# A change to a kernel

A Trainium2 kernel in raw Bass. Each change is traced through the code before it is run; then its result is given, and at the end why.

## The inputs

From the reference program:

~~~python
kernel_name = 'mk_gnn_ffn_d2_gnn_r8_9b8a14'
~~~

The reference program's inputs, by name, type and shape:

~~~text
x: float32 [1250, 512]
src: int32 [40000]
dst: int32 [40000]
L0_gnn_Ws_self: float32 [3, 512, 512]
L0_gnn_Ws_neigh: float32 [3, 512, 512]
L0_gnn_bs: float32 [3, 512]
L0_ffn_gate_w: float32 [16, 512]
L0_ffn_expert_bias: float32 [16]
L0_ffn_shared_gate_up: float32 [1024, 512]
L0_ffn_shared_down: float32 [512, 512]
L0_ffn_expert_gate_up: float32 [16, 1024, 512]
L0_ffn_expert_down: float32 [16, 512, 512]
L1_gnn_norm1_g: float32 [512]
L1_gnn_norm1_b: float32 [512]
L1_gnn_norm2_g: float32 [512]
L1_gnn_norm2_b: float32 [512]
L1_gnn_W_conv: float32 [512, 512]
L1_gnn_b_conv: float32 [512]
L1_gnn_Wq: float32 [512, 512]
L1_gnn_Wk: float32 [512, 512]
L1_gnn_Wv: float32 [512, 512]
L1_gnn_Wo: float32 [512, 512]
L1_gnn_proj: float32 [256, 64]
L1_ffn_input_patterns: float32 [256, 512]
L1_ffn_process_input_weights: float32 [1024, 256]
L1_ffn_process_values: float32 [1024, 256]
L1_ffn_output_input_weights: float32 [256, 256]
L1_ffn_output_patterns: float32 [256, 512]
~~~

## The kernel

This version passes the check below. Parts that the changes do not touch are left out, as marked.

~~~python
from contextlib import ExitStack
import concourse.bass as bass
import concourse.mybir as mybir
F32 = mybir.dt.float32
F32R = mybir.dt.float32r
BF16 = mybir.dt.bfloat16
FP16 = mybir.dt.float16
I32 = mybir.dt.int32
U32 = mybir.dt.uint32
ALU = mybir.AluOpType
ACT = mybir.ActivationFunctionType
AX = mybir.AxisListType
N_TOK, D = 1250, 512
TP = 125
NT = N_TOK // TP
KD = D // 128
# ... lines 17 to 43 left out
HEADS, DH, M_FEAT, N_DENSE = 8, 64, 256, 256
DENSE_TILES = -(-N_DENSE // TP)
# ... lines 46 to 55 left out
    def up(self):
        self.n += 1
        return 1
def build(nc, a):
    with ExitStack() as ctx:
        def sb(name, shape, dt=F32):
            return ctx.enter_context(nc.sbuf_tensor("sb_" + name, shape, dt))[:]
        def sem(name):
            return ctx.enter_context(nc.semaphore(name))
# ... lines 65 to 68 left out
        x_res = sb("x_res", [TP, NT, D])
        A_ROW = 1260
        a_reg = sb("a_reg", [128, NT * A_ROW])
        adj = a_reg[0:TP].rearrange("p (s n) -> p s n", s=NT)
        adj_hi = a_reg[0:TP].bitcast(BF16).rearrange("p (s n h) -> p s n h", s=NT, h=2)[:, :, :, 1]
        htok, htok_r = sb_twice("htok", [TP, NT, D])
# ... lines 75 to 79 left out
        w_reg, w_reg_r = sb_twice("w_reg", [128, 2, 6 * 1024])
        w_conv_flat = w_conv.rearrange("p k n -> p (k n)")
        blk = sb("blk", [128, 3584])
        ident = sb("ident", [128, 128])
        inv_deg = sb("inv_deg", [TP, NT])
        stats = sb("stats", [TP, NT, 6])
        whole_f = stats.rearrange("p t s -> p (t s)")[:, 0:N_EXP]
        mv = sb("mv", [TP, NT, 2])
        rstd = sb("rstd", [TP, NT])
        eps = sb("eps", [128, 1])
# ... lines 90 to 110 left out
        before = sb("before", [TP, TP], BF16)
# ... lines 112 to 119 left out
        psum = ctx.enter_context(nc.psum_tensor("psum", [128, 8, 512], F32))
# ... lines 121 to 197 left out
        tab_i = blk[0:1, 3230:3230 + TAB].bitcast(I32)
        shared_steps = [(o, w, f) for o, w in TOK_CHUNKS for f in range(KD)]
        xg = blk[:, 0:512]
        xgT = blk[:, 512:1024].rearrange("p (k n) -> p k n", k=KD)
        hid = blk[:, 1024:1536]
        hidT = blk[:, 1536:2048].rearrange("p (k n) -> p k n", k=KD)
        silg = blk[:, 2048:2560].rearrange("p (h n) -> p h n", h=2)
        y_blk = blk[:, 2560:3072]
        idx_all = blk[:, 3072:3072 + UNITS - PER_BLOCK + 1].bitcast(I32)
        idx = blk[:, 3228:3229].bitcast(I32)
        LAST_SLOT = 2
        a_slots = (1, 0)
        def expert_slot(slot):
            return w_reg[:, slot, :] if slot < LAST_SLOT else hT_conv[:, 0:6 * 1024]
        def expert_views(slot):
            w = expert_slot(slot)
            return (w[:, 0:W_UP].rearrange("p (k n) -> p k n", k=KD),
                    w[:, W_UP:].rearrange("p (k n) -> p k n", k=KD))
# ... lines 216 to 226 stand in the diff
        qf = w_reg[:, 0, 4096:5120].rearrange("p (r t m) -> p r t m", r=2, t=2)
        kf = w_reg[:, 0, 5120:6144].rearrange("p (r t m) -> p r t m", r=2, t=2)
        qfT = w_reg[:, 1, 1040:1552].rearrange("p (m n) -> p m n", m=2)
        conv_lo_rows = [w_reg_r[0:TP, 1, 1552 + i * D:1552 + (i + 1) * D] for i in range(NT - 2)] + [
            sil_r.rearrange("p h n -> p (h n)")[0:TP, 0:D], z_last]
        conv_ring = [hT_conv_r[0:TP, n * HALF_T * TP:(n + 1) * HALF_T * TP] for n in range(4)]
        v_ext = w_reg[:, 1, 0:1040].rearrange("p (t h d) -> p t h d", t=2, h=HEADS)
        attnT = w_reg[:, 0, 4096:6096].rearrange("p (k n) -> p k n", k=KD)
        sq = [w_reg[:, 1, 2576 + n * 1024:3600 + n * 1024].rearrange("p (f n) -> p f n", f=KD) for n in range(2)]
        h_attn = w_reg[0:TP, 0, 2048:4096].rearrange("p (t d) -> p t d", d=D)
        diag = s3[:, 0:32].rearrange("p (q t h) -> p q t h", q=2, t=2)
        k_max = s3[:, 32:40]
        k_max8, k_diag = s3[0:HEADS, 40:41], s3[0:HEADS, 41:49]
        ones8 = s3[0:HEADS, 49:177]
        k_bias = s3[:, 180:196].rearrange("p (t h) -> p t h", t=2)
        q_max = s3[:, 196:212].rearrange("p (t h) -> p t h", t=2)
        q_bias = s3[:, 212:228].rearrange("p (t h) -> p t h", t=2)
        rden = s3[:, 228:244].rearrange("p (t h) -> p t h", t=2)
# ... lines 245 to 251 stand in the diff
        w_pv = w_conv_flat.rearrange("p (k n) -> p k n", n=D_PV)
        w_oi_flat = z_reg[:, 2500:3012]
        w_oi_r = w_oi_flat.rearrange("p (k n) -> p k n", k=2)
        w_pi = w_reg[:, 0, 2048:4096].rearrange("p (k n) -> p k n", k=2)
        w_ip = w_reg[:, 0, 4096:5120].rearrange("p (k n) -> p k n", k=KD)
        w_op = w_reg[:, 0, 5120:6144].rearrange("p (k n) -> p k n", k=2)
        actsT = z_reg[:, 0:2 * N_TOK].rearrange("p (k n) -> p k n", k=2)
        acts = a_reg[0:TP, 0:NT * N_PROC].rearrange("p (t n) -> p t n", n=N_PROC)
        wexp = [a_reg[0:TP, 10240:11264], a_reg[0:TP, 11264:12288], htok_flat[:, 4096:5120]]
# ... lines 261 to 268 left out
        ch = blk[0:TP, 0:400]
# ... lines 270 to 275 left out
        bad_i = blk[0:1, 400:400 + NT].bitcast(I32)
        ones_col = blk[0:TP, 420:421]
        top_s = blk[0:TP, 424:432]
        ld_edges, ld_x, ld_w0, ld_w1, ld_router = (sem("ld_" + n) for n in ("edges", "x", "w0", "w1", "router"))
        ld_shared_up, ld_shared_down = (sem("ld_shared_" + n) for n in ("up", "down"))
        ld_up = [sem(f"ld_slot{n}_up") for n in range(3)]
        ld_down = [sem(f"ld_slot{n}_down") for n in range(3)]
        ld_wconv, ld_qkv, ld_wo, ld_proj, ld_norms, ld_last, ld_values = (
            sem("ld_" + n) for n in ("wconv", "qkv", "wo", "proj", "norms", "last", "values"))
        rows_stored = [sem(f"rows_stored{n}") for n in range(4)]
        list_zeroed, outs_filled, list_scattered = (sem(n) for n in ("list_zeroed", "outs_filled", "list_scattered"))
        ld_take = [sem(f"ld_take{r}") for r in range(NT)]
        out_stored = sem("out_stored")
        v_own, g_own = (sem(n) for n in ("vector_own", "pool_own"))
        edge_pool, edge_vec, dst_turned, runs_spread = (
            sem(n) for n in ("edge_pool", "edge_vec", "dst_turned", "runs_spread"))
        IDENT, IOTAS, WIN_IOTA, TURNS, A_ZERO = 2, 4, 5, 7, 8
        CONSTS, DST_F, NEG_LO, KEY0, REACH, KEY = 5, 6, 7, 8, 11, 13
        lo_squared, lo_ready, hot_ready, adj_mm, adj_added = (
            sem(n) for n in ("lo_squared", "lo_ready", "hot_ready", "adj_mm", "adj_added"))
        adj_whole, above_seen, flag_mm, flag_ready = (
            sem(n) for n in ("adj_whole", "above_seen", "flag_mm", "flag_ready"))
        deg_mm, deg_in, deg_turned, self_in, bias_added = (
            sem(n) for n in ("deg_mm", "deg_in", "deg_turned", "self_in", "bias_added"))
        ln_moments, ln_std, ln_out = (sem(n) for n in ("ln_moments", "ln_std", "ln_out"))
        turned, hT_in = sem("turned"), sem("hT_in")
        z_mm, z_hi, z_lo = (sem(n) for n in ("z_mm", "z_hi", "z_lo"))
        counts_in, half_mm = (sem(n) for n in ("counts_in", "half_mm"))
        self_mm, neigh_mm, self_added, node_sum, x_gnn = (
            sem(n) for n in ("self_mm", "neigh_mm", "self_added", "node_sum", "x_gnn"))
        route_pool, route_pe, route_act, route_vec = (sem("route_" + n) for n in ("pool", "pe", "act", "vec"))
# ... lines 307 to 310 left out
        gate_mm, up_mm, sil_ready, hid_s_ready, down_mm, x_shared = (
            sem(n) for n in ("gate_mm", "up_mm", "sil_ready", "hid_s_ready", "down_mm", "x_shared"))
        s_pass, s_idx, s_col, s_row, s_out = (
            sem(n) for n in ("gather_may_go", "idx_in", "idx_column", "rows_in", "block_out"))
        s_xt, s_xe, s_gu, s_sil, s_hid, s_ht, s_he, s_dn, s_y = (sem(n) for n in (
            "x_turned", "x_copied", "gate_up", "silu", "hidden", "hid_turned", "hid_copied", "down", "block_y"))
        slot_free, stored, experts_over, take_added = (
            sem(n) for n in ("slot_free", "blocks_stored", "experts_over", "take_added"))
        qkv_mm, qk_in, v_in, sq_ready = (sem(n) for n in ("qkv_mm", "qk_in", "v_in", "sq_ready"))
        prep_pe, prep_vec, bn_var, bn_std, xn_ready = (
            sem(n) for n in ("prep_pe", "prep_vec", "bn_var", "bn_std", "xn_ready"))
        XN_COEF = KD + 1
        DIAG_MM, KM_MM, KMAX_TURNED, K_BIAS_MM = 1, 9, 10, 11
        MEAN_W, HALF, V_ONES, DIAG, KM_READ, K_MAX8, K_DIAG, K_BIAS = 1, 4, 5, 6, 14, 15, 17, 19
        head_pe, head_vec, head_act = (sem("head_" + n) for n in ("pe", "vec", "act"))
# ... lines 326 to 336 stand in the diff
            sem(n) for n in ("thr_guess", "thr_refined", "thr_final", "counted_a", "counted_b", "counted_c"))
        neg_ready, bad_ready, bad_mm, bad_in, exp_ready = (
            sem(n) for n in ("neg_ready", "bad_ready", "bad_mm", "bad_in", "exp_ready"))
        weighed, w_inv_ready, w_turned, wT_in, agg_mm, agg_in = (
            sem(n) for n in ("weighed", "w_inv_ready", "w_turned", "wT_in", "agg_mm", "agg_in"))
# ... lines 342 to 347 stand in the diff
            return ins
        def tile(i):
            return slice(i * TP, (i + 1) * TP)
        def vec_moments(e, n, i):
            e.bn_stats(stats[:, i, :], x_res[:, i, :]).then_inc(v_own, v.up())
            e.wait_ge(v_own, v.n)
            e.bn_aggr(mv[:, i, :], stats[:, i, :]).then_inc(ln_moments, 1)
        def act_std(e, n, i):
            e.wait_ge(ln_moments, n * NT + i + 1)
            e.activation(rstd[:, i:i + 1], mv[:, i, 1:2], ACT.Sqrt, bias=eps[0:TP, :]).then_inc(ln_std, 1)
        def vec_rstd(e, n, i):
            e.wait_ge(ln_std, n * NT + i + 1)
            e.reciprocal(rstd[:, i:i + 1], rstd[:, i:i + 1]).then_inc(v_own, v.up())
            rstd_step[i] = v.n
        def vec_normed(e, n, i, out):
            e.wait_ge(v_own, rstd_step[i])
            e.tensor_scalar(out, x_res[:, i, :], mv[:, i, 0:1], rstd[:, i:i + 1],
                            ALU.subtract, ALU.mult).then_inc(ln_out, 1)
        def pe_turn(e, src, b):
            for k in range(KD):
                ins = e.transpose(psum[:, b, k * TP:(k + 1) * TP], src[:, k * 128:(k + 1) * 128], ident[0:TP, 0:TP])
            ins.then_inc(turned, 1)
        def act_turned(e, i, b, func=None):
            view = psum[:, b, 0:KD * TP].rearrange("p (k n) -> p k n", k=KD)
            if func is None:
                e.copy(hT[:, :, tile(i)], view).then_inc(hT_in, 1)
            else:
                e.activation(hT[:, :, tile(i)], view, func).then_inc(hT_in, 1)
# ... lines 376 to 386 left out
        def of_tiles(t, s, first=0, last=NT):
            return [first + t - s] if 0 <= t - s < last - first else []
        v, g_ = Count(), Count()
        rstd_step = {}
        Z_BEFORE, SUMS_IN_TURNS = 4, 6
# ... lines 392 to 429 left out
        def sync(e):
            e.dma_start(src_i, a["src"]).then_inc(ld_edges, 16)
            e.dma_start(dst_i, a["dst"]).then_inc(ld_edges, 16)
            e.dma_start(x_res[0:112], x_dram[0:112]).then_inc(ld_x, 16)
            e.dma_start(x_res[112:TP], x_dram[112:TP]).then_inc(ld_x, 16)
            e.dma_start(blk[0:TP, 0:N_GNN * D], a["L0_gnn_bs"].partition_broadcast(TP)).then_inc(ld_w0, 16)
            e.dma_start(w_flat[:, 0:2 * KD * D], a["w_gnn"][:, 0:2 * KD * D]).then_inc(ld_w0, 16)
            e.dma_start(w_flat[:, 2 * KD * D:], a["w_gnn"][:, 2 * KD * D:]).then_inc(ld_w1, 16)
            e.dma_start(gate_w.rearrange("p k n -> p (k n)"), a["L0_ffn_gate_w"]).then_inc(ld_router, 16)
            e.dma_start(bias16, a["L0_ffn_expert_bias"].partition_broadcast(TP)).then_inc(ld_router, 16)
            e.wait_ge(z_lo, 3 * NT)
            e.dma_start(w_reg[:, 0, 0:W_UP], a["w_shared"][:, 0:W_UP]).then_inc(ld_shared_up, 16)
            e.dma_start(w_reg[:, 0, W_UP:], a["w_shared"][:, W_UP:]).then_inc(ld_shared_down, 16)
            for i in range(NT):
                e.wait_ge(ln_out, NT + i + 1)
# ... lines 445 to 469 left out
            e.dma_start(w_reg[:, 1, :], a["w_qkv"]).then_inc(ld_qkv, 16)
# ... lines 471 to 473 left out
                e.dma_start(projT[h * 64:h * 64 + 64, :], a["projT"]).then_inc(ld_proj, 16)
            e.dma_start(n1[:, 0, :], a["L1_gnn_norm1_g"]).then_inc(ld_proj, 16)
            e.dma_start(n1[:, 1, :], a["L1_gnn_norm1_b"]).then_inc(ld_proj, 16)
# ... lines 477 to 485 stand in the diff
            e.wait_ge(neigh_mm, 4 * NT)
            e.dma_start(w_oi_flat, a["w_oi"]).then_inc(ld_values, 16)
            for i in range(NT):
                e.wait_ge(x_last, i + 1)
                e.dma_start(o_dram[i], x_res[:, i, :]).then_inc(out_stored, 16)
# ... lines 491 to 510 left out
        def gpsimd(e):
            e.memset(ident, 0.0).then_inc(edge_pool, 1)
# ... lines 513 to 524 left out
            e.memset(a_reg[:, A_ROW * NT // 2:], 0.0).then_inc(edge_pool, 1)
# ... lines 526 to 566 left out
            total = block_at(e, end)
            e.wait_ge(s_xt, total + 1)
            e.sem_inc(s_pass, 1)
            pool_gather(e, total, DUMMY, UNIT)
            e.wait_ge(stored, 1)
# ... lines 572 to 584 stand in the diff
                   allow_small_or_imprecise_dtypes=True).then_inc(chosen_pool, 1)
            for i in range(NT):
                e.wait_ge(thr_final, i + 1)
                if i >= 2:
# ... lines 589 to 593 left out
        def act_z_hi(e, l, i, b):
            e.wait_ge(z_mm, l * NT + i + 1)
            e.copy(z_hi_rows[i], psum[0:TP, b, :]).then_inc(z_hi, 1)
        def act_counts(e, l, i):
            for h in range(2):
                n = 2 * i + h
                before_it = n - (3 if l < N_GNN else 4)
                if before_it >= 0:
                    e.wait_ge(neigh_mm if before_it % 2 else half_mm, l * NT + before_it // 2 + 1)
                elif n == 0 and l > 0:
                    e.wait_ge(neigh_mm, l * NT)
                e.copy(counts_at(l, n), adj[:, h * HALF_T:(h + 1) * HALF_T, tile(i)]).then_inc(counts_in, 1)
        def act_self(e, i):
            e.wait_ge(self_mm, i + 1)
            e.copy(self_view(i), psum[0:TP, 5, 0:KD * TP].rearrange("p (k n) -> p k n", k=KD)).then_inc(self_in, 1)
            e.copy(self_tail[:, i, :], psum[0:TP, 5, KD * TP:D]).then_inc(self_in, 1)
# ... lines 610 to 615 left out
        def act_copy_rows(e, g):
            e.wait_ge(s_xt, g + 2)
            e.copy(xgT.rearrange("p k n -> p (k n)"), psum[:, 0, :]).then_inc(s_xe, 1)
        def act_block(e, g, unit):
# ... lines 620 to 625 left out
            e.copy(y_blk, psum[:, 5, :]).then_inc(s_y, 1)
            e.wait_ge(s_y, g + 2)
            e.dma_start(outs_dram[bass.ds(unit_of(e, unit) * UNIT, SLOTS), :], y_blk).then_inc(s_out, 16)
        def act_unit(e, g, unit):
# ... lines 630 to 634 left out
            e.copy(y_blk[:, 0:128], psum[:, 5, 0:128]).then_inc(s_y, 1)
# ... lines 636 to 644 left out
        def act_exp(e, i):
# ... lines 646 to 648 left out
            e.activation(wexp[i % 3], acts[:, i, :], ACT.Exp, bias=neg_max[:, i:i + 1]).then_inc(exp_ready, 1)
        def act_bad(e, i):
            e.wait_ge(bad_mm, i + 1)
            e.copy(bad_i[:, i:i + 1], psum[0:1, 0, 0:1]).then_inc(bad_in, 1)
        def act_count_below(e, i):
# ... lines 654 to 656 left out
            e.activation(junk[:, 0, :], below[:, i % 2, :], ACT.Identity, accum_out=cnt[:, i:i + 1]).then_inc(counted_c, 1)
        def act_projected(e, n):
            if n < 4:
                e.wait_ge(qkv_mm, n + 1)
                e.mul(qk[n // 2][:, 2 * (n % 2):2 * (n % 2) + 2, :].rearrange("p f n -> p (f n)"),
                      psum[:, n, :], scale).then_inc(qk_in, 1)
# ... lines 663 to 666 left out
        def act_head_features(e, h):
            r, bk, bq = h % 2, 2 * (h % 2), 2 * (h % 2) + 1
            e.wait_ge(head_pe, PER_HEAD_PE * h + K_MM)
            e.wait_ge(prep_vec, K_BIAS)
            if h >= 2:
                e.wait_ge(head_pe, PER_HEAD_PE * (h - 2) + KV_MM)
            for s in range(2):
                e.activation(kf[:, r, s, :], psum[:, bk, s * 256:(s + 1) * 256], ACT.Exp,
                             bias=k_bias[:, s, h:h + 1]).then_inc(head_act, 1)
# ... lines 676 to 678 left out
            for s in range(2):
                e.activation(qf[:, r, s, :], psum[:, bq, s * 256:(s + 1) * 256], ACT.Exp,
                             bias=q_bias[:, s, h:h + 1]).then_inc(head_act, 1)
# ... lines 682 to 686 left out
        def scalar(e):
            e.wait_ge(edge_vec, NEG_LO)
            e.wait_ge(edge_pool, IOTAS)
            for t in range(STEPS):
                if t < STATIC_RUNS:
                    if t >= 2:
                        e.wait_ge(lo_ready, t - 1)
                    for j in range(3):
                        c = RUN * t + j
                        e.activation(sq_lo[t % 2][:, j, :], neg_iota, ACT.Square, bias=neg_lo[:, c:c + 1],
                                     scale=-1.0).then_inc(lo_squared, 1)
                if 1 <= t <= STATIC_RUNS:
# ... lines 699 to 702 left out
                    e.activation(hot_lo[r % 2][:, 0:3, :], sq_lo[r % 2], ACT.Relu, bias=1.0,
                                 scale=-1.0).then_inc(lo_ready, 1)
# ... lines 705 to 722 left out
            for n, (o, w) in enumerate(TOK_CHUNKS):
                e.wait_ge(deg_mm, 1)
                e.copy(deg_row[:, o:o + w], psum[0:1, n, 0:w]).then_inc(deg_in, 1)
# ... lines 726 to 746 left out
            e.dma_start(outs_dram[FILL_FROM:, :].rearrange("(b p) d -> p b d", p=SLOTS),
                        zero_rows.unsqueeze(1).to_broadcast([128, (N_SLOTS - FILL_FROM) // SLOTS, D])).then_inc(outs_filled, 16)
            e.wait_ge(x_gnn, NT)
            for c, (o, w) in enumerate(TOK_CHUNKS):
                e.wait_ge(route_pe, c + 1)
                e.copy(logits_t[:, o:o + w], psum[0:N_EXP, c % 2, 0:w]).then_inc(route_act, 1)
# ... lines 753 to 773 left out
            total = block_at(e, end)
            e.wait_ge(s_out, total * 16 + 16)
            e.sem_inc(stored, 1)
            for t in range(NT + 2):
                for i in of_tiles(t, 0):
                    act_std(e, 2, i)
                if t == NT:
                    e.wait_ge(qk_in, 4)
                    for n in range(2):
                        e.square(sq[n], qk[n]).then_inc(sq_ready, 1)
# ... lines 784 to 786 left out
                for n in of_tiles(t, DENSE_TILES + 1, 0, 6):
                    act_projected(e, n)
            e.wait_ge(bn_var, KD)
            e.activation(bsc, bmv[:, :, 1], ACT.Sqrt, bias=eps).then_inc(bn_std, 1)
            e.wait_ge(bn_var, XN_COEF)
            for k in range(2, KD):
                e.activation(hT[:, k, :], hT[:, k, :], ACT.Identity, bias=bsh[:, k:k + 1],
                             scale=bsc[:, k:k + 1]).then_inc(xn_ready, 1)
# ... lines 795 to 808 left out
            for i in range(SUMS_IN_TURNS + 1, NT - 1):
                act_counts(e, 3, i)
            e.wait_ge(head_pe, PER_HEAD_PE * HEADS)
            for i in range(4):
# ... lines 813 to 830 stand in the diff
                e.activation(actsT[:, n % 2, o:o + w], psum[:, n, 0:w], ACT.Gelu).then_inc(ia_in, 1)
            e.wait_ge(x_two, NT + 1)
            for t in range(NT + 2):
# ... lines 834 to 856 left out
            for t in range(EARLY, NT + 5):
# ... lines 858 to 864 left out
                for i in of_tiles(t, 4):
# ... lines 866 to 868 left out
                    e.copy(aggT[:, i % 2], psum[:, 4, 0:2 * TP].rearrange("p (k n) -> p k n", k=2)).then_inc(aggT_in, 1)
# ... lines 870 to 877 left out
                for i in of_tiles(t, 3):
# ... lines 879 to 882 left out
                    e.activation(agg[:, i % 2, :], psum[0:TP, 3, 0:D_PV], ACT.Copy,
                                 scale=w_inv[:, i:i + 1]).then_inc(agg_in, 1)
# ... lines 885 to 890 left out
        def vec_z(e, l, i, b, lo_rows):
            e.wait_ge(z_hi, l * NT + i + 1)
            e.tensor_tensor(lo_rows[i], psum[0:TP, b, :], z_hi_rows[i].bitcast(F32), ALU.subtract).then_inc(z_lo, 1)
        def vec_first_node_sum(e, i):
            row, cols = node_row[:, i % 2, :], KD * TP
            e.wait_ge(self_in, 2 * i + 2)
            e.wait_ge(neigh_mm, i + 1)
            e.wait_ge(turned, NT + i - 1 if i >= 2 else NT)
            e.scalar_tensor_tensor(row[:, 0:cols].rearrange("p (k n) -> p k n", k=KD),
                                   psum[0:TP, 5 + i % 2, 0:cols].rearrange("p (k n) -> p k n", k=KD),
                                   inv_deg[:, i:i + 1], self_view(i), ALU.mult, ALU.add).then_inc(bias_added, 1)
# ... lines 902 to 905 left out
        def vec_node_sum(e, l, i):
# ... lines 907 to 910 left out
            e.wait_ge(neigh_mm, n + 1)
# ... lines 912 to 950 left out
        def vec_table(e):
# ... lines 952 to 981 left out
            e.tensor_tensor(tab_f[:, T_BLOCK:T_BLOCK + N_TURNS], blocks_to, blocks_in, ALU.subtract).then_inc(v_own, v.up())
# ... lines 983 to 1011 left out
        def vec_token_stats(e, c):
            first, last = STAT_TILES[c]
            e.wait_ge(hT_in, 4 * NT + last)
            for k in range(KD):
                e.bn_stats(bst[:, k, c, :], hT[:, k, first * TP:last * TP]).then_inc(v_own, v.up())
        def vec_head_features(e, h):
# ... lines 1018 to 1024 left out
            e.scalar_tensor_tensor(q_bias[:, :, h], diag[:, 0, :, h], -1.0, q_max[:, :, h], ALU.mult,
                                   ALU.subtract).then_inc(head_vec, 1)
            e.wait_ge(head_act, PER_HEAD_ACT * h + QF_EXP)
            e.tensor_scalar(qf[:, r], qf[:, r], inv_root_m, K_EPS, ALU.mult, ALU.add).then_inc(head_vec, 1)
        def vec_head_products(e, h):
# ... lines 1030 to 1038 left out
            e.reciprocal(rden[:, :, h], rden[:, :, h]).then_inc(v_own, v.up())
            e.wait_ge(v_own, v.n)
            for s in range(2):
                e.tensor_scalar(attn[:, s, h * DH:(h + 1) * DH], out[:, s, 0:DH], rden[:, s, h:h + 1], None,
                                ALU.mult).then_inc(head_vec, 1)
# ... lines 1044 to 1050 stand in the diff
        def vec_guess(e, i):
            c = slice(i, i + 1)
            e.wait_ge(acts_in, 2 * i + 2)
            e.tensor_scalar(thr[:, c], act_sum[:, i, 0:1], act_sum[:, i, 1:2], GUESS, ALU.add,
# ... lines 1055 to 1091 left out
        def vec_weigh(e, i):
# ... lines 1093 to 1110 left out
            e.reciprocal(w_inv[:, i:i + 1], w_sum[:, i:i + 1]).then_inc(w_inv_ready, 1)
        def vec_keys(e):
            e.tensor_scalar(base, first_dst, float(N_TOK - WIN), None, ALU.min).then_inc(v_own, v.up())
            e.tensor_tensor(by_run(gap), by_run(dst_f), first_dst.unsqueeze(2).to_broadcast([TP, RUNS, RUN]),
                            ALU.subtract).then_inc(v_own, v.up())
            e.wait_ge(v_own, v.n)
            e.tensor_tensor(by_run(key), by_run(key0), base.unsqueeze(2).to_broadcast([TP, RUNS, RUN]),
                            ALU.subtract).then_inc(v_own, v.up())
# ... lines 1119 to 1121 left out
        def vector(e):
# ... lines 1123 to 1126 left out
            e.memset(eps, NORM_EPS).then_inc(edge_vec, 1)
            e.memset(minus_exact, -EXACT).then_inc(v_own, v.up())
            e.memset(a_reg[:, 0:A_ROW * NT // 2], 0.0).then_inc(v_own, v.up())
# ... lines 1130 to 1135 left out
            e.scalar_tensor_tensor(neg_lo, tile_i, float(TP), src_i, ALU.mult, ALU.subtract).then_inc(edge_vec, 1)
# ... lines 1137 to 1149 left out
            e.tensor_tensor(run_span, psum[0:TP, 1, RUNS:2 * RUNS], first_dst, ALU.subtract).then_inc(v_own, v.up())
# ... lines 1151 to 1302 left out
            e.reciprocal(denom, denom).then_inc(v_own, v.up())
# ... lines 1304 to 1332 left out
            e.tensor_tensor(base_f, base_f, n_unit_f, ALU.subtract).then_inc(v_own, v.up())
# ... lines 1334 to 1360 left out
            for i in range(NT):
                e.wait_ge(down_mm, i + 1)
                e.tensor_tensor(x_res[:, i, :], x_res[:, i, :], psum[0:TP, 2 + i % 6, :], ALU.add).then_inc(x_shared, 1)
# ... lines 1364 to 1376 left out
            for i in range(NT):
                vec_taken(e, i)
                e.wait_ge(take_added, TOP_K * (i + 1))
                vec_moments(e, 2, i)
# ... lines 1381 to 1387 stand in the diff
                        e.memset(half[odd * DH:(odd + 1) * DH, odd:odd + 1], 0.5).then_inc(prep_vec, 1)
                if i == 7:
                    vec_token_stats(e, 0)
            vec_rstd(e, 2, NT - 1)
            vec_normed(e, 2, NT - 1, htok[:, NT - 1, :])
            e.wait_ge(qkv_mm, 6)
            e.memset(v_ext[:, :, :, DH:DH + 1], 1.0).then_inc(prep_vec, 1)
# ... lines 1395 to 1400 left out
            e.tensor_copy(diag.rearrange("p q t h -> p (q t h)"), psum[:, 0, 0:4 * HEADS]).then_inc(prep_vec, 1)
            e.wait_ge(bn_std, 1)
            e.reciprocal(bsc, bsc).then_inc(v_own, v.up())
# ... lines 1404 to 1409 left out
            e.tensor_tensor(bsh, n1[:, 1, :], bsh, ALU.subtract).then_inc(bn_var, 1)
# ... lines 1411 to 1414 left out
            for h in range(HEADS):
                e.wait_ge(prep_pe, DIAG_MM + h + 1)
                e.reduce_max(k_max[:, h:h + 1], psum[:, 1 + h % 3, :], AX.X).then_inc(prep_vec, 1)
# ... lines 1418 to 1420 left out
            e.reduce_max(k_max8, psum[0:HEADS, 4, 0:128], AX.X).then_inc(prep_vec, 1)
            e.wait_ge(prep_vec, K_MAX8)
            e.tensor_scalar(k_diag, ident[0:HEADS, 0:HEADS], k_max8, None, ALU.mult).then_inc(prep_vec, 1)
            e.memset(ones8, 1.0).then_inc(prep_vec, 1)
            vec_z(e, 3, 2, 6, conv_lo_rows)
            e.wait_ge(prep_pe, K_BIAS_MM)
            for s in range(2):
                e.scalar_tensor_tensor(k_bias[:, s, :], diag[:, 1, s, :], -1.0, psum[:, 5, 0:HEADS], ALU.mult,
                                       ALU.subtract).then_inc(prep_vec, 1)
            vec_z(e, 3, 3, 7, conv_lo_rows)
            e.wait_ge(ld_norms, 3 * 16)
            for t in range(HEADS + 1):
# ... lines 1433 to 1436 left out
                for what, i in conv_work[t]:
                    if what == "z":
                        vec_z(e, 3, i, 6 + i % 2, conv_lo_rows)
                    else:
                        vec_convolved(e, i)
            for s in range(2):
                e.wait_ge(at_turned, s + 1)
                e.tensor_copy(attnT[:, :, s * 128:(s + 1) * 128],
                              psum[:, s, :].rearrange("p (k n) -> p k n", k=KD)).then_inc(attnT_in, 1)
            e.wait_ge(attnT_in, 2)
# ... lines 1447 to 1484 stand in the diff
                    e.wait_ge(counted_b, i + 1)
                    vec_refine(e, i, thr_final)
                for i in of_tiles(t, 2):
# ... lines 1488 to 1498 left out
            for t in range(EARLY, NT + 5):
                for i in of_tiles(t, 5):
                    e.wait_ge(pat_mm, i + 1)
                    e.tensor_tensor(x_res[:, i, :], x_res[:, i, :], psum[0:TP, 6 + i % 2, :], ALU.add).then_inc(x_last, 1)
# ... lines 1503 to 1508 left out
        def pe_z(e, l, i, w, b):
            group(e, psum[0:TP, b, :], [(hT[:, k, tile(i)], w[:, k, :]) for k in range(KD)]).then_inc(z_mm, 1)
        def pe_first_product(e, n):
# ... lines 1512 to 1516 left out
            if n % 8 == 0:
                e.wait_ge(hT_in, i + 1)
# ... lines 1519 to 1527 left out
        def pe_neighbours(e, flag, l, i, b, lo_rows):
            pairs = [(s, z) for s in range(NT) for z in (z_hi_rows, lo_rows)]
            with e.If(flag > 0):
# ... lines 1531 to 1536 left out
                ins.then_inc(neigh_mm, 1)
            with e.Else():
# ... lines 1539 to 1545 left out
                ins.then_inc(neigh_mm, 1)
# ... lines 1547 to 1594 left out
        def pe_unit(e, slot, landing, g):
# ... lines 1596 to 1609 left out
            e.transpose(psum[:, 3, 0:128], hid[:, 0:128], ident).then_inc(s_ht, 2)
# ... lines 1611 to 1621 left out
        def pe_slot_free(e):
            e.matmul(psum[0:1, 6, 0:2], ident[:, 0:1], ident[:, 0:2], start=True, stop=True).then_inc(slot_free, 1)
        def pe_turn_normed(e, i):
            e.wait_ge(ln_out, 2 * NT + i + 1)
            if i >= 2:
                e.wait_ge(hT_in, 4 * NT + i - 1)
            pe_turn(e, htok[:, i, :], 6 + i % 2)
# ... lines 1629 to 1631 left out
                e.wait_ge(z_lo, 3 * NT + i - 1)
            pe_z(e, 3, i, w_conv, 6 + i % 2)
        def pe_conv_sum(e, flag, i):
            e.wait_ge(z_lo, 4 * NT)
# ... lines 1636 to 1641 stand in the diff
                ins = e.matmul(psum[:, b, s * 256:(s + 1) * 256], qk[n][rows, h // 2, s * 128:(s + 1) * 128],
                               projT[rows, :], start=True, stop=True)
            return ins
        def pe_head_features(e, h):
# ... lines 1646 to 1649 left out
        def pe_head_products(e, h):
# ... lines 1651 to 1660 left out
            for m in range(2):
                for s in range(2):
                    ins = e.transpose(psum[:, 5, m * 256 + s * 128:m * 256 + (s + 1) * 128],
                                      qf[:, r, s, m * 128:(m + 1) * 128], ident)
# ... lines 1665 to 1672 left out
        def tensor(e):
# ... lines 1674 to 1680 left out
            for t in range(STATIC_RUNS):
                for i in every(t, FIRST_LN + 4, 2):
                    e.wait_ge(ln_out, i + 1)
                    if i >= 2:
                        e.wait_ge(hT_in, i - 1)
# ... lines 1686 to 1719 left out
            flag = e.value_load(lo_flag[0:1, 0:1], min_val=0, max_val=1)
# ... lines 1721 to 1726 left out
            for l in range(N_GNN):
                if l > 0:
                    for i in range(NT):
                        n = l * NT + i
                        e.wait_ge(hT_in, n + 1)
# ... lines 1732 to 1734 left out
                for t in range(NT + after):
                    for i in of_tiles(t, after):
                        n = (l + 1) * NT + i
                        if l == N_GNN - 1:
                            e.wait_ge(ln_out, NT + i + 1)
# ... lines 1740 to 1784 left out
            group(e, psum[:, 0, 256:256 + N_EXP], [(ones_b, picked[:, j, :]) for j in range(NT)]).then_inc(route_pe, 1)
# ... lines 1786 to 1817 left out
            e.matmul(psum[0:1, 6, 0:2], ident[:, 0:1], ident[:, 0:2], start=True, stop=True).then_inc(experts_over, 1)
            for i in range(DENSE_TILES):
                pe_turn_normed(e, i)
            e.wait_ge(hT_in, 4 * NT + DENSE_TILES)
# ... lines 1822 to 1838 left out
            e.wait_ge(prep_vec, HALF)
# ... lines 1840 to 1849 left out
            for h in range(HEADS):
                if h >= 3:
                    e.wait_ge(prep_vec, DIAG + h - 2)
# ... lines 1853 to 1855 left out
            e.wait_ge(prep_vec, KM_READ)
            e.transpose(psum[0:HEADS, 4, 0:128], k_max, ident).then_inc(prep_pe, 1)
            pe_conv_z(e, 2)
            e.wait_ge(prep_vec, K_DIAG)
            e.matmul(psum[:, 5, 0:HEADS], ones8, k_diag, start=True, stop=True).then_inc(prep_pe, 1)
            pe_conv_z(e, 3)
            e.wait_ge(prep_vec, K_BIAS)
            e.wait_ge(hT_in, 5 * NT)
            for t in range(HEADS + 1):
# ... lines 1865 to 1868 left out
                for what, i in conv_work[t]:
                    if what == "z":
                        pe_conv_z(e, i)
                    else:
                        pe_conv_sum(e, flag, i)
            e.wait_ge(head_vec, PER_HEAD_VEC * HEADS)
            for s in range(2):
                for k in range(KD):
                    ins = e.transpose(psum[:, s, k * 128:(k + 1) * 128], attn[:, s, k * 128:(k + 1) * 128], ident)
                ins.then_inc(at_turned, 1)
            pe_conv_sum(e, flag, SUMS_IN_TURNS)
            e.wait_ge(attnT_in, 3)
# ... lines 1881 to 1904 stand in the diff
                (o, w), f = TOK_CHUNKS[n // 2], n % 2
                group(e, psum[:, n, 0:w], [(w_ip[:, k, f * 128:(f + 1) * 128], hT[:, k, o:o + w])
                                           for k in range(KD)]).then_inc(ia_mm, 1)
            e.wait_ge(ia_in, 6)
            for i in range(NT):
                for h in range(2):
# ... lines 1911 to 1913 left out
                    group(e, psum[0:TP, n % 4, :], [(actsT[:, k, tile(i)], w_pi[:, k, h * 512:(h + 1) * 512])
# ... lines 1915 to 1917 left out
            for t in range(EARLY, NT + 5):
                for i in of_tiles(t, 3):
                    e.wait_ge(w_inv_ready, i + 1)
                    for g in range(2):
                        if i >= 1:
                            e.wait_ge(wT_in, 2 * (i - 1) + g + 1)
                        for k in range(4):
                            c = (4 * g + k) * 128
                            ins = e.transpose(psum[:, 1 + g, k * TP:(k + 1) * TP], wexp[i % 3][:, c:c + 128],
                                              ident[0:TP, 0:TP])
# ... lines 1928 to 1967 left out
def host_arrays(inputs):
# ... lines 1969 to 1981 left out
    out["w_qkv"] = np.concatenate([by_blocks(g[n]) for n in ("L1_gnn_Wq", "L1_gnn_Wk", "L1_gnn_Wv")], axis=1)
    out["w_last"] = np.concatenate([by_blocks(w) for w in (
        g["L1_gnn_Wo"], g["L1_ffn_process_input_weights"].T, g["L1_ffn_input_patterns"].T,
        g["L1_ffn_output_patterns"])], axis=1)
# ... lines 1986 to 1995 stand in the diff
    import numpy as np
    import concourse.bacc as bacc
    from concourse.bass_utils import run_bass_kernel_spmd
# ... lines 1999 to 2002 left out
    aps["out"] = nc.dram_tensor("out", [N_TOK, D], F32, kind="ExternalOutput").ap()
# ... lines 2004 to 2006 left out
~~~

## The check

Each version is built for the chip and then run in the instruction-level simulator with its race detector on. The run must end, and the outputs must be finite and agree with the reference within bounds. A version can fail by a data race, a semaphore race, a deadlock, NaN or inf, wrong values, a read of memory that it has not written, or a refusal by the build. The simulator fills memory that was never written with NaN and refuses most reads of bytes that still belong to an earlier tile.

## Change 1, to the kernel above

~~~diff
--- before.py
+++ after.py
@@ -216,11 +216,12 @@
         ring = z_reg[0:TP, :].rearrange("p (r n) -> p r n", n=D)
         w_q, w_k, w_v = (w_reg[:, 1, n * 2048:(n + 1) * 2048].rearrange("p (k n) -> p k n", k=KD) for n in range(3))
         w_o = w_reg[:, 0, 0:2048].rearrange("p (k n) -> p k n", k=KD)
-        rows3 = blk[0:TP, 0:1536].rearrange("p (m d) -> p m d", d=D)
+        b_conv = blk[0:TP, 0:D]
+        diag_s, diag_c = (blk[:, (1 + n) * D:(2 + n) * D] for n in range(2))
         attn = blk[:, 1536:2560].rearrange("p (t d) -> p t d", d=D)
         projT = blk[:, 2560:2816]
         kv = blk[:, 2816:3076].rearrange("p (r m d) -> p r m d", r=2, m=2)
-        mean_w = blk[0:TP, 3076:3201]
+        ones_w = blk[:, 3076:3201]
         half = blk[:, 3202:3204]
         s3 = blk[:, 3204:3584]
         qk = [w_reg[:, 0, 2048 + n * 1024:3072 + n * 1024].rearrange("p (f n) -> p f n", f=KD) for n in range(2)]
@@ -245,7 +246,12 @@
         bst = s3[:, 250:322].rearrange("p (k c s) -> p k c s", k=KD, c=3)
         bmv = s3[:, 322:330].rearrange("p (k s) -> p k s", k=KD)
         bsc, bsh = s3[:, 330:334], s3[:, 334:338]
-        squares = a_reg[0:TP, 0:NT * D].rearrange("p (t n) -> p t n", n=D)
+        squares = [w_reg[0:TP, 1, n * D:(n + 1) * D] for n in range(3)] + [
+            blk[0:TP, 1536 + n * D:1536 + (n + 1) * D] for n in range(3)]
+        n2 = s3[:, 340:348].rearrange("p (m k) -> p m k", m=2)
+        sums_a, sums2 = s3[:, 348:356], s3[:, 356:364]
+        factor2, shift2, std2 = s3[:, 364:368], s3[:, 32:36], s3[:, 36:40]
+        norm_shift = s3[0:TP, 0:NT]
         sc2 = w_reg[0:TP, 1, 1552:1552 + D]
         scale = DH ** -0.25
         inv_root_m = M_FEAT ** -0.5
@@ -326,11 +332,11 @@
         K_MM, Q_MM, KV_MM, QF_TURNED, ATT_MM, PER_HEAD_PE = 1, 2, 3, 4, 5, 5
         KF, Q_BIAS, QF, KV_IN, ATT, PER_HEAD_VEC = 1, 2, 3, 4, 6, 6
         KF_EXP, QF_EXP, QFT_IN, PER_HEAD_ACT = 2, 4, 5, 5
-        at_turned, attnT_in, ha_mm, ha_in, shifted = (
-            sem(n) for n in ("at_turned", "attnT_in", "ha_mm", "ha_in", "shifted"))
-        conv_added, y_ready, mean_mm, centered, squared, var_mm, var_std, scaled_vec, scaled_pool, x_two = (
-            sem(n) for n in ("conv_added", "y_ready", "mean_mm", "centered", "squared", "var_mm",
-                             "var_std", "scaled_vec", "scaled_pool", "x_two"))
+        at_turned, attnT_in, ha_mm, ha_in, sq_summed = (
+            sem(n) for n in ("at_turned", "attnT_in", "ha_mm", "ha_in", "sq_summed"))
+        conv_added, y_ready, centered, x_mm, ln_coef, scaled_pool, x_two = (
+            sem(n) for n in ("conv_added", "y_ready", "centered", "x_mm", "ln_coef", "scaled_pool", "x_two"))
+        bn2_pe, bn2_act, bn2_vec = (sem(n) for n in ("bn2_pe", "bn2_act", "bn2_vec"))
         ia_mm, ia_in, chosen_pool, proc_mm, acts_in = (
             sem(n) for n in ("ia_mm", "ia_in", "chosen_pool", "proc_mm", "acts_in"))
         thr_guess, thr_refined, thr_final, counted_a, counted_b, counted_c = (
@@ -342,6 +348,10 @@
         agg_turned, aggT_in, o_mm, outT_in, pat_mm, x_last = (
             sem(n) for n in ("agg_turned", "aggT_in", "o_mm", "outT_in", "pat_mm", "x_last"))
         BELOW = 2
+        LEAD_MEAN, SUMS_A, SUMS_B, FACTOR_ROW = 1, 2, 3, 4
+        SQUARED, STD, DIAG_C, ROW_IN = NT, NT + 1, NT + 1 + KD, NT + 2 + KD
+        VAR, DIAG_S, SHIFT = 1, 1 + KD, 2 + KD
+        LEAD = 6
         def group(e, out, pairs):
             for n, (l, r) in enumerate(pairs):
                 ins = e.matmul(out, l, r, start=(n == 0), stop=(n == len(pairs) - 1))
@@ -477,9 +487,10 @@
             e.wait_ge(take_added, TOP_K * NT)
             e.dma_start(w_conv_flat, a["L1_gnn_W_conv"]).then_inc(ld_wconv, 16)
             e.dma_start(w_reg[:, 0, 0:KD * D], a["w_last"][:, 0:KD * D]).then_inc(ld_wo, 16)
-            for n, name in enumerate(("L1_gnn_b_conv", "L1_gnn_norm2_g", "L1_gnn_norm2_b")):
-                e.dma_start(rows3[:, n, :], a[name].partition_broadcast(TP)).then_inc(ld_norms, 16)
-            e.wait_ge(y_ready, NT)
+            e.dma_start(b_conv, a["L1_gnn_b_conv"].partition_broadcast(TP)).then_inc(ld_norms, 16)
+            e.dma_start(n2[:, 0, :], a["L1_gnn_norm2_g"]).then_inc(ld_norms, 16)
+            e.dma_start(n2[:, 1, :], a["L1_gnn_norm2_b"]).then_inc(ld_norms, 16)
+            e.wait_ge(centered, NT)
             e.dma_start(w_reg[:, 0, KD * D:], a["w_last"][:, KD * D:]).then_inc(ld_last, 16)
             e.wait_ge(z_mm, 4 * NT)
             e.dma_start(w_conv_flat, a["w_values"]).then_inc(ld_values, 16)
@@ -572,13 +583,14 @@
             e.wait_ge(down_mm, NT)
             for i in range(NT):
                 pool_take(e, i)
-            e.wait_ge(ld_norms, 3 * 16)
-            for i in range(NT):
-                e.wait_ge(ln_out, 2 * NT + i + 1)
-                e.tensor_tensor(x_res[:, i, :], x_res[:, i, :], rows3[:, 2, :], ALU.add).then_inc(shifted, 1)
-            e.wait_ge(scaled_vec, 1)
-            e.wait_ge(squared, NT)
+            for i in range(1, LEAD):
+                e.wait_ge(bn2_act, i + 1)
+                if i >= 2:
+                    e.wait_ge(sq_summed, i - 1)
+                e.tensor_tensor(squares[0], squares[0], squares[i], ALU.add).then_inc(sq_summed, 1)
+            e.wait_ge(bn2_act, ROW_IN)
             for i in range(1, NT, 2):
+                e.wait_ge(centered, i + 1)
                 e.tensor_tensor(htok[:, i, :], htok[:, i, :], sc2, ALU.mult).then_inc(scaled_pool, 1)
             e.wait_ge(x_two, NT)
             e.iota(iota16, [[1, 16]], base=0, channel_multiplier=0,
@@ -813,18 +825,29 @@
                 e.wait_ge(ha_mm, i + 1)
                 e.copy(h_attn[:, i, :], psum[0:TP, 2 + i, :]).then_inc(ha_in, 1)
             act_counts(e, 3, NT - 1)
-            e.wait_ge(neigh_mm, 4 * NT)
             for i in range(NT):
                 e.wait_ge(centered, i + 1)
-                e.square(squares[:, i, :], htok[:, i, :]).then_inc(squared, 1)
-            e.wait_ge(var_mm, 1)
-            e.activation(sc2, psum[0:TP, 1, :], ACT.Sqrt, bias=eps[0:TP, :]).then_inc(var_std, 1)
-            for t in range(NT + 4):
+                if i >= LEAD:
+                    e.wait_ge(sq_summed, i - LEAD + 1)
+                e.square(squares[i if i < LEAD else i - LEAD + 1], htok[:, i, :]).then_inc(bn2_act, 1)
+            e.wait_ge(bn2_vec, VAR)
+            e.activation(std2, sums2[:, KD:], ACT.Sqrt, bias=eps).then_inc(bn2_act, 1)
+            e.wait_ge(bn2_vec, SHIFT)
+            for k in range(KD):
+                e.activation(diag_c[:, k * 128:(k + 1) * 128], ident, ACT.Copy,
+                             scale=shift2[:, k:k + 1]).then_inc(bn2_act, 1)
+            e.wait_ge(bn2_pe, FACTOR_ROW)
+            e.copy(sc2, psum[0:TP, 2, :]).then_inc(bn2_act, 1)
+            for t in range(NT + 5):
+                for i in of_tiles(t, 2):
+                    act_std(e, 3, i)
+                for i in of_tiles(t, 3):
+                    e.wait_ge(ln_coef, i + 1)
+                    e.activation(htok[:, i, :], x_res[:, i, :], ACT.Identity, bias=norm_shift[:, i:i + 1],
+                                 scale=rstd[:, i:i + 1]).then_inc(ln_out, 1)
                 for i in of_tiles(t, 4):
                     e.wait_ge(turned, 5 * NT + i + 1)
                     act_turned(e, i, i % 6)
-                for i in of_tiles(t, 2):
-                    act_std(e, 3, i)
             for n in range(6):
                 o, w = TOK_CHUNKS[n // 2]
                 e.wait_ge(ia_mm, n + 1)
@@ -1044,7 +1067,7 @@
         def vec_convolved(e, i):
             e.wait_ge(neigh_mm, 3 * NT + i + 1)
             total = psum[0:TP, 6 + i % 2, :]
-            e.scalar_tensor_tensor(total, total, inv_deg[:, i:i + 1], rows3[:, 0, :], ALU.mult,
+            e.scalar_tensor_tensor(total, total, inv_deg[:, i:i + 1], b_conv, ALU.mult,
                                    ALU.add).then_inc(v_own, v.up())
             e.wait_ge(v_own, v.n)
             e.scalar_tensor_tensor(htok[:, i, :], total, 0.0, htok[:, i, :], ALU.max, ALU.add).then_inc(conv_added, 1)
@@ -1381,7 +1404,7 @@
                 if i == DENSE_TILES:
                     e.wait_ge(stored, 1)
                     e.wait_ge(experts_over, 1)
-                    e.memset(mean_w, 1.0 / N_TOK).then_inc(prep_vec, 1)
+                    e.memset(ones_w, 1.0).then_inc(prep_vec, 1)
                     e.memset(half, 0.0).then_inc(prep_vec, 1)
                     e.wait_ge(prep_vec, MEAN_W + 1)
                     for odd in range(2):
@@ -1447,38 +1470,66 @@
             e.tensor_copy(attnT[:, :, N_DENSE:4 * TP],
                           attnT[:, :, N_DENSE - 1:N_DENSE].to_broadcast([128, KD, 4 * TP - N_DENSE])).then_inc(attnT_in, 1)
             vec_convolved(e, SUMS_IN_TURNS)
-            for i in range(NT):
-                if i > SUMS_IN_TURNS:
-                    vec_convolved(e, i)
+            for i in range(LEAD):
                 e.wait_ge(conv_added, i + 1)
-                e.wait_ge(ha_in, min(i, 3) + 1)
+                e.wait_ge(ha_in, min(i, DENSE_TILES) + 1)
                 e.tensor_tensor(htok[:, i, :], htok[:, i, :], h_attn[:, min(i, DENSE_TILES), :],
                                 ALU.add).then_inc(y_ready, 1)
-            e.wait_ge(mean_mm, 1)
+            vec_convolved(e, SUMS_IN_TURNS + 1)
+            e.wait_ge(bn2_pe, LEAD_MEAN)
+            off, rest_h = psum[0:TP, 0, :], h_attn[:, DENSE_TILES, :]
+            e.wait_ge(y_ready, LEAD)
+            e.scalar_tensor_tensor(rest_h, off, -1.0 / (LEAD * TP), rest_h, ALU.mult, ALU.add).then_inc(v_own, v.up())
             for i in range(NT):
-                e.tensor_tensor(htok[:, i, :], htok[:, i, :], psum[0:TP, 0, :], ALU.subtract).then_inc(centered, 1)
-            e.wait_ge(var_std, 1)
-            e.reciprocal(sc2, sc2).then_inc(v_own, v.up())
-            e.wait_ge(v_own, v.n)
-            e.tensor_tensor(sc2, sc2, rows3[:, 1, :], ALU.mult).then_inc(scaled_vec, 1)
-            e.wait_ge(scaled_vec, 1)
-            e.wait_ge(squared, NT)
+                if i > SUMS_IN_TURNS + 1:
+                    vec_convolved(e, i)
+                if i < LEAD:
+                    e.scalar_tensor_tensor(htok[:, i, :], off, -1.0 / (LEAD * TP), htok[:, i, :], ALU.mult,
+                                           ALU.add).then_inc(centered, 1)
+                else:
+                    e.wait_ge(conv_added, i + 1)
+                    e.wait_ge(v_own, v.n)
+                    e.tensor_tensor(htok[:, i, :], htok[:, i, :], rest_h, ALU.add).then_inc(centered, 1)
+            e.wait_ge(bn2_pe, SUMS_A)
+            e.tensor_scalar(sums_a, psum[:, 1, 0:2 * KD], 1.0 / N_TOK, None, ALU.mult).then_inc(v_own, v.up())
+            e.wait_ge(v_own, v.n)
+            e.wait_ge(bn2_pe, SUMS_B)
+            e.scalar_tensor_tensor(sums2, psum[:, 3, 0:2 * KD], 1.0 / N_TOK, sums_a, ALU.mult,
+                                   ALU.add).then_inc(v_own, v.up())
+            e.wait_ge(v_own, v.n)
+            e.tensor_tensor(sums_a[:, 0:KD], sums2[:, 0:KD], sums2[:, 0:KD], ALU.mult).then_inc(v_own, v.up())
+            e.wait_ge(v_own, v.n)
+            e.tensor_tensor(sums2[:, KD:], sums2[:, KD:], sums_a[:, 0:KD], ALU.subtract).then_inc(bn2_vec, 1)
+            e.wait_ge(bn2_act, STD)
+            e.reciprocal(std2, std2).then_inc(v_own, v.up())
+            e.wait_ge(v_own, v.n)
+            e.wait_ge(ld_norms, 3 * 16)
+            e.tensor_tensor(factor2, std2, n2[:, 0, :], ALU.mult).then_inc(v_own, v.up())
+            e.wait_ge(v_own, v.n)
+            for k in range(KD):
+                e.tensor_scalar(diag_s[:, k * 128:(k + 1) * 128], ident, factor2[:, k:k + 1], None,
+                                ALU.mult).then_inc(bn2_vec, 1)
+            e.tensor_tensor(shift2, sums2[:, 0:KD], factor2, ALU.mult).then_inc(v_own, v.up())
+            e.wait_ge(v_own, v.n)
+            e.tensor_tensor(shift2, n2[:, 1, :], shift2, ALU.subtract).then_inc(bn2_vec, 1)
+            e.wait_ge(bn2_act, ROW_IN)
             for t in range(NT + 3):
-                for i in of_tiles(t, 3):
-                    vec_normed(e, 3, i, htok[:, i, :])
                 for i in of_tiles(t, 2):
                     vec_rstd(e, 3, i)
+                    e.wait_ge(v_own, rstd_step[i])
+                    e.scalar_tensor_tensor(norm_shift[:, i:i + 1], mv[:, i, 0:1], -1.0, rstd[:, i:i + 1], ALU.mult,
+                                           ALU.mult).then_inc(ln_coef, 1)
                 for i in of_tiles(t, 1):
                     e.wait_ge(x_two, i + 1)
                     vec_moments(e, 3, i)
                 for i in of_tiles(t, 0):
                     if i % 2 == 0:
-                        e.tensor_tensor(htok[:, i, :], htok[:, i, :], sc2, ALU.mult).then_inc(scaled_vec, 1)
-                        e.wait_ge(scaled_vec, 1 + i // 2 + 1)
+                        e.tensor_tensor(htok[:, i, :], htok[:, i, :], sc2, ALU.mult).then_inc(v_own, v.up())
+                        e.wait_ge(v_own, v.n)
                     else:
                         e.wait_ge(scaled_pool, i // 2 + 1)
-                    e.wait_ge(shifted, i + 1)
-                    e.tensor_tensor(x_res[:, i, :], x_res[:, i, :], htok[:, i, :], ALU.add).then_inc(x_two, 1)
+                    e.wait_ge(x_mm, i + 1)
+                    e.tensor_tensor(x_res[:, i, :], htok[:, i, :], psum[0:TP, 6 + i % 2, :], ALU.add).then_inc(x_two, 1)
             e.memset(ones_col, 1.0).then_inc(x_two, 1)
             for t in range(NT + 3):
                 for i in of_tiles(t, 3):
@@ -1636,6 +1687,8 @@
             if i >= 2:
                 e.wait_ge(conv_added, i - 1)
             pe_neighbours(e, flag, 3, i, 6 + i % 2, conv_lo_rows)
+        def pe_residual(e, i):
+            e.matmul(psum[0:TP, 6 + i % 2, :], ident[0:TP, 0:TP], x_res[:, i, :], start=True, stop=False)
         def pe_features(e, n, h, b):
             rows = slice(64 * (h % 2), 64 * (h % 2) + 64)
             for s in range(2):
@@ -1881,24 +1934,51 @@
             e.wait_ge(ld_wo, 16)
             for i in range(4):
                 group(e, psum[0:TP, 2 + i, :], [(attnT[:, k, tile(i)], w_o[:, k, :]) for k in range(KD)]).then_inc(ha_mm, 1)
-            for i in range(SUMS_IN_TURNS + 1, NT - 1):
+            pe_conv_sum(e, flag, SUMS_IN_TURNS + 1)
+            for i in range(LEAD):
+                e.wait_ge(y_ready, i + 1)
+                ins = e.matmul(psum[0:TP, 0, :], ones_w[0:TP, :], htok[:, i, :], start=(i == 0), stop=(i == LEAD - 1))
+            ins.then_inc(bn2_pe, 1)
+            for i in range(SUMS_IN_TURNS + 2, NT):
                 pe_conv_sum(e, flag, i)
-            for i in range(NT):
-                if i == SUMS_IN_TURNS + 1:
-                    pe_conv_sum(e, flag, NT - 1)
-                e.wait_ge(y_ready, i + 1)
-                ins = e.matmul(psum[0:TP, 0, :], mean_w, htok[:, i, :], start=(i == 0), stop=(i == NT - 1))
-            ins.then_inc(mean_mm, 1)
-            for i in range(NT):
-                e.wait_ge(squared, i + 1)
-                ins = e.matmul(psum[0:TP, 1, :], mean_w, squares[:, i, :], start=(i == 0), stop=(i == NT - 1))
-            ins.then_inc(var_mm, 1)
+            e.wait_ge(centered, NT - 1)
+            for k in range(KD):
+                group(e, psum[:, 1, k:k + 1], [(htok[:, i, k * 128:(k + 1) * 128], ones_w[0:TP, 0:1])
+                                               for i in range(LEAD, NT - 1)])
+            e.wait_ge(sq_summed, LEAD - 1)
+            e.wait_ge(bn2_act, SQUARED - 1)
+            for k in range(KD):
+                ins = group(e, psum[:, 1, KD + k:KD + k + 1], [(squares[n][:, k * 128:(k + 1) * 128], ones_w[0:TP, 0:1])
+                                                               for n in range(NT - LEAD)])
+            ins.then_inc(bn2_pe, 1)
+            e.wait_ge(conv_added, NT - 1)
+            pe_residual(e, 0)
+            e.wait_ge(centered, NT)
             e.wait_ge(ha_in, 4)
-            for i in range(NT):
-                e.wait_ge(ln_out, 3 * NT + i + 1)
-                if i >= 6:
-                    e.wait_ge(hT_in, 5 * NT + i - 5)
-                pe_turn(e, htok[:, i, :], i % 6)
+            for k in range(KD):
+                group(e, psum[:, 3, k:k + 1], [(htok[:, NT - 1, k * 128:(k + 1) * 128],
+                                                                  ones_w[0:TP, 0:1])])
+            e.wait_ge(bn2_act, SQUARED)
+            for k in range(KD):
+                ins = group(e, psum[:, 3, KD + k:KD + k + 1], [(squares[NT - LEAD][:, k * 128:(k + 1) * 128],
+                                                                        ones_w[0:TP, 0:1])])
+            ins.then_inc(bn2_pe, 1)
+            e.wait_ge(conv_added, NT)
+            pe_residual(e, 1)
+            e.wait_ge(bn2_vec, DIAG_S)
+            e.matmul(psum[0:TP, 2, :], ones_w, diag_s, start=True, stop=True).then_inc(bn2_pe, 1)
+            e.wait_ge(bn2_act, DIAG_C)
+            for t in range(NT + 3):
+                for i in of_tiles(t, 0):
+                    if i >= 2:
+                        e.wait_ge(x_two, i - 1)
+                        pe_residual(e, i)
+                    e.matmul(psum[0:TP, 6 + i % 2, :], ones_w, diag_c, start=False, stop=True).then_inc(x_mm, 1)
+                for i in of_tiles(t, 3):
+                    e.wait_ge(ln_out, 3 * NT + i + 1)
+                    if i >= 6:
+                        e.wait_ge(hT_in, 5 * NT + i - 5)
+                    pe_turn(e, htok[:, i, :], i % 6)
             e.wait_ge(hT_in, 6 * NT)
             e.wait_ge(ld_last, 16)
             for n in range(6):
@@ -1986,10 +2066,9 @@
     out["w_values"] = by_blocks(g["L1_ffn_process_values"])
     out["w_oi"] = by_blocks(g["L1_ffn_output_input_weights"].T)
     out["projT"] = np.ascontiguousarray(g["L1_gnn_proj"].T)
-    for n in ("L1_gnn_norm1_g", "L1_gnn_norm1_b"):
+    for n in ("L1_gnn_norm1_g", "L1_gnn_norm1_b", "L1_gnn_norm2_g", "L1_gnn_norm2_b"):
         out[n] = np.ascontiguousarray(g[n].reshape(KD, 128).T)
-    for n in ("L1_gnn_b_conv", "L1_gnn_norm2_g", "L1_gnn_norm2_b"):
-        out[n] = g[n]
+    out["L1_gnn_b_conv"] = g["L1_gnn_b_conv"]
     out["L1_gnn_W_conv"] = by_blocks(g["L1_gnn_W_conv"])
     return out
 def kernel(**inputs):
~~~

### Trace

1. The diff, hunk by hunk.
 - Views: `rows3` becomes `b_conv` (blk 0:512), `diag_s` (512:1024) and `diag_c` (1024:1536). `mean_w` becomes a 128-row `ones_w` (3076:3201).
 - `squares` moves from `a_reg` to six slots: w_reg[.,1,0:1536] and blk 1536:3072. `n2`, `sums_a`, `sums2`, `factor2`, `shift2`, `std2` and `norm_shift` go into `s3`.
 - Semaphores: 15 names replaced by 15 names. Step constants and `LEAD = 6` are added.
 - Sync: new norm loads; the `w_last` load waits on `centered`.
 - Pool: adds squares, and drops the shift of `x_res`.
 - ACT: squares, std, `diag_c`, `sc2`, and the final normalisation.
 - Vector: lead mean, centring, coefficients, final add from PSUM.
 - PE: sums in banks 0, 1, 3, factor row in bank 2, residual in banks 6 and 7.
 - Host: norm2 arrays are reshaped to [128, 4].

2. Step counts. `bn2_pe` is raised by the lead mean (1), sums A (2), sums B (3) and the factor row (4), matching the constants. `bn2_act` gets 10 squares, Sqrt (11), four `diag_c` (15) and the `sc2` copy (16), so SQUARED=10, STD=11, DIAG_C=15 and ROW_IN=16 agree. `bn2_vec` gets the variance subtract (1), four `diag_s` (5) and `shift2` (6), matching VAR, DIAG_S and SHIFT. Each has one raising engine.

3. Start of the chain, looking for a cycle. PE does sum 6, the `ha_mm` groups, then sum 7, which needs `conv_added` 6. Vector has already done `vec_convolved(6)`, then writes six `y_ready`, needing `ha_in` up to 4. ACT makes counts 7 and 8, copies the four `ha` tiles, then counts 9. Counts 8 needs at most tile 6's sum and counts 9 at most tile 7's sum; both precede the PE wait for `y_ready`. PE's lead mean gives `bn2_pe` 1, for which vector waits after `vec_convolved(7)`. That needs only PE sum 7, already issued. No cycle.

4. Centring. `rest_h` is rewritten after `e.wait_ge(y_ready, LEAD)`, so tiles 3 to 5 have read the old value. Tiles 6 to 9 wait on `v_own` before reading it. At i=8 and i=9 the convolution runs first, and PE's sums 8 and 9 need only `conv_added` 7 and 8. Vector writes `htok[0..5]` only after LEAD_MEAN, so PE has finished reading them. After centring, the lead rows sum to zero, so the mean needs only tiles 6 to 9: sums A covers range(6, 9), sums B tile 9.

5. Are squares overwritten too early? Tile 6 goes to slot 1 after `sq_summed` 1, tile 7 to slot 2 after 2, tile 8 to slot 3 after 3, tile 9 to slot 4 after 4. Pool's add of slot i posts `sq_summed` i, so each slot has been read. Pool's running add waits `sq_summed, i - 1` from i=2, which covers its own read after write. PE sums slots 0 to 3 after `sq_summed` 5 and `bn2_act` 9, then slot 4 after 10. All ten tiles are counted once.

6. Old contents under the slots: v_ext and qfT (w_reg 1, 0:1552), attn, projT and kv (blk 1536:3076). Their last readers are PE's head features, head products and transposes. ACT writes only after `centered` 1, which follows `bn2_pe` 1, raised by a later PE matmul. The Trainium skill's tensor engine page says matmuls start and end in program order, so those reads are over. `ones_w` starts at 3076, past slot 5's end at 3072. `sc2` at 1552:2064 lies over `conv_lo_rows[0]`; the copy waits FACTOR_ROW, after the last conv sum. All closed.

7. PSUM. Bank 0 is free after `attnT_in` 3. Bank 1 likewise. Bank 3 waits `ha_in` 4, and bank 2 comes later on PE. Vector reads bank 1 after SUMS_A and bank 3 after SUMS_B, while PE has moved on. Bank 6 takes residual 0 after `conv_added` 9 (tile 8 read), bank 7 after `conv_added` 10.
 The column sums open with start several times in one bank. The Trainium skill's PSUM page says the start clears bits, not data, and each column group is finished before the next starts, so earlier columns survive. The residual group stays open in bank 6 while banks 7, 3 and 2 are started: other banks, so its bits stand.

8. Values. `sums2` is the mean and the mean square; the subtract gives the variance. `factor2` is g/std, `shift2` is b − mean·factor. `ones_w` against a diagonal block gives that row on all 125 outputs, K=128; the memset covers all 128 rows of `ones_w`. `ident` and both diagonals are full as well. Residual plus shift plus `htok * sc2` is the old formula. `n2` [128, 4] matches the reshaped host arrays, and `factor2` follows a wait of `ld_norms` 48.

9. Final pipeline. PE t=0,1 need no residual; t=2 needs `x_two` 1. At t=3 PE posts `x_mm` 4, then waits `ln_out` of tile 0: vector forms its `ln_coef` at t=2, ACT writes it at t=3 after `act_std(1)`, whose moments vector gives at t=2. Middle, t=6: PE waits `x_two` 5, posts `x_mm` 7, turns tile 3, whose `ln_coef` is vector's t=5. Turn 6 at t=9 waits `hT_in` 51, which ACT posts at t=4. Last: PE t=12 turns tile 9, ACT t=13 copies it inside range(15). Banks 0 to 5 for turns never meet 6 and 7.
 The residual of tile i+2 waits `x_two` i+1, so vector has read the bank. Vector overwrites `x_res[i]` after `x_mm`, when PE has read it.

10. `htok` reuse. Pool scales odd tiles after ROW_IN, which follows every square and both PE sums. ACT overwrites `htok[i]` after `ln_coef`, after vector's final add. `rstd` is awaited through `rstd_step[i]` before `norm_shift`.

11. Operands. Each Vector instruction takes one PSUM tensor at most; Pool touches only SBUF; all SBUF pairs start at partition 0. ACT Copy with a per-partition scale is legal.

12. The `w_last` load overwrites `h_attn` and attnT: `centered` NT follows every read of `h_attn`, and PE's reads of attnT precede the lead mean. The removed `neigh_mm` wait on ACT guarded the old `a_reg` squares, now gone. Pool's removed shift leaves `x_res` with its plain value, which the residual wants.

13. `n2` and `norm_shift` sit in `s3`, within its 380 columns (highest 368). `n1` and `iota16` are placed in left-out lines, so an overlap there cannot be judged. The table at blk 3230 belongs to the expert phase, and Pool passes `stored` before the takes that gate the load.

14. Weighing. No printed line gives a fault. The riskiest new access is reuse of square slots 1 to 4 by ACT while Pool adds them; `e.wait_ge(sq_summed, i - LEAD + 1)` closes it. Remaining doubt lies in the unseen placements of step 13. The forecast is a pass.

Verdict before the run: it passes the check (chance of passing: 80 in 100).

### Result

The version passed the check.

## Why change 1 passed

A near version failed with a data race:

~~~text
PsumBankConflict: PSUM bank conflict (core 0): DVE READ(psum) and the earlier PE WRITE(psum) both use PSUM bank 1, partitions 0-31, and nothing orders them: the earlier instruction is PE instruction #3499 and engine DVE is only synchronized with PE instructions through #3490.
Prior Instruction I-12460 :  PE Matmult out=[dt.float32@psum_set+527:[[4096, 128], [1, 1]]] in=[dt.float32@sb_blk_set+3076:[[3584, 125], [1, 1]], dt.float32@sb_blk_set+2432:[[3584, 125], [1, 128]]] start_tensor_calc=True stop_tensor_calc=True tile_size=(128, 128) tile_position=(0, 0)  update:S[bn2_pe]++1
[cut]
~~~

From that version to this one:

~~~diff
--- before.py
+++ after.py
@@ -1495,5 +1495,5 @@
             e.wait_ge(v_own, v.n)
             e.wait_ge(bn2_pe, SUMS_B)
-            e.scalar_tensor_tensor(sums2, psum[:, 1, 2 * KD:4 * KD], 1.0 / N_TOK, sums_a, ALU.mult,
+            e.scalar_tensor_tensor(sums2, psum[:, 3, 0:2 * KD], 1.0 / N_TOK, sums_a, ALU.mult,
                                    ALU.add).then_inc(v_own, v.up())
             e.wait_ge(v_own, v.n)
@@ -1955,15 +1955,15 @@
             pe_residual(e, 0)
             e.wait_ge(centered, NT)
+            e.wait_ge(ha_in, 4)
             for k in range(KD):
-                group(e, psum[:, 1, 2 * KD + k:2 * KD + k + 1], [(htok[:, NT - 1, k * 128:(k + 1) * 128],
+                group(e, psum[:, 3, k:k + 1], [(htok[:, NT - 1, k * 128:(k + 1) * 128],
                                                                   ones_w[0:TP, 0:1])])
             e.wait_ge(bn2_act, SQUARED)
             for k in range(KD):
-                ins = group(e, psum[:, 1, 3 * KD + k:3 * KD + k + 1], [(squares[NT - LEAD][:, k * 128:(k + 1) * 128],
+                ins = group(e, psum[:, 3, KD + k:KD + k + 1], [(squares[NT - LEAD][:, k * 128:(k + 1) * 128],
                                                                         ones_w[0:TP, 0:1])])
             ins.then_inc(bn2_pe, 1)
             e.wait_ge(conv_added, NT)
             pe_residual(e, 1)
-            e.wait_ge(ha_in, 4)
             e.wait_ge(bn2_vec, DIAG_S)
             e.matmul(psum[0:TP, 2, :], ones_w, diag_s, start=True, stop=True).then_inc(bn2_pe, 1)
~~~

The place most easily broken is the handover of the two partial sums from PE to Vector. Sums A stay in bank 1: `e.tensor_scalar(sums_a, psum[:, 1, 0:2 * KD], ...)` waits only for `SUMS_A`. PE does not wait for that read before it starts sums B. What keeps this right is that sums B go to another bank, `psum[:, 3, k:k + 1]` and `psum[:, 3, KD + k:KD + k + 1]`, read by Vector after `SUMS_B`. Moving `e.wait_ge(ha_in, 4)` ahead of them guards bank 3's earlier contents.

The near version put sums B into bank 1, columns 8 to 15. Its message names a PE write at 527, which is 512 + 15, the last sums B column; the input at 2432 is the last 128 columns of square slot 4. PE #3490 to #3499 is nine apart: the residual and eight sums B matmuls, so #3490 is likely the end of sums A. The DVE read is not printed in full; it is likely the `sums_a` read.

The rule, from the message and the Trainium skill's PSUM page, is that ordering goes by bank and quadrant, so disjoint columns do not help.

The trace in hindsight. The forecast was right. Step 7 decided it: "Vector reads bank 1 after SUMS_A and bank 3 after SUMS_B, while PE has moved on" is the separation that the near version lacked. The semaphore counts, the slot reuse in step 5 and the pipeline trips in step 9 recount correctly. Step 14 called the square slots riskiest; the near version's run points to the bank handover instead. Step 13 left the placement of `n1` and `iota16` open because those lines are left out; the pass settles both for the simulator, while behaviour on a chip is not run.

To carry over. When a sum is split so that one engine reads the first part while PE computes the second, check that the second part goes to a different PSUM bank (or at least a different quadrant) or waits for the read; disjoint columns of one bank and quadrant do not suffice.
